# A change to a kernel

A Trainium2 kernel in raw Bass. Each change is traced through the code before it is run; then its result is given, and at the end why.

## The reference

~~~python
import numpy as np
import jax
import jax.numpy as jnp
def _softmax(x, axis=-1):
    return jax.nn.softmax(x, axis=axis)
def _gelu(x):
    return jax.nn.gelu(x, approximate=True)
def _silu(x):
    return jax.nn.silu(x)
def _sigmoid(x):
    return jax.nn.sigmoid(x)
def _layernorm(x, axis=-1, eps=1e-05):
    m = jnp.mean(x, axis=axis, keepdims=True)
    v = jnp.var(x, axis=axis, keepdims=True)
    return (x - m) / jnp.sqrt(v + eps)
def _scatter_add(tgt, idx, src, axis=0):
    return tgt.at[idx].add(src)
def _segment_sum(src, seg, n):
    return jax.ops.segment_sum(src, seg, n)
kernel_name = 'mk_xattn_ffn_d1_seqx_r2_228e2e'
def setup_inputs(seed: int=0):
    np.random.seed(seed)
    _w = jnp.asarray
    def _rec_inputs():
        import jax
        import jax.numpy as jnp
        _rk = jax.random.key(seed)
        x = -0.000125 + 0.9999 * jax.random.normal(jax.random.fold_in(_rk, 1), (8, 1024, 1024), jnp.float32)
        _lenS = 1024 - jax.random.randint(jax.random.fold_in(_rk, 7), (8,), 0, max(1, 1024 // 4) + 1, jnp.int32)
        _lenS2 = 64 - jax.random.randint(jax.random.fold_in(_rk, 8), (8,), 0, max(1, 64 // 4) + 1, jnp.int32)
        _ctx_2048P = jax.random.normal(jax.random.fold_in(_rk, 11), (8, 16, 1024), jnp.float32)
        _ctx_2048c = jax.random.dirichlet(jax.random.fold_in(_rk, 511), 0.3 * jnp.ones((16,), jnp.float32), (8, 64))
        _ctx_2048t = jnp.einsum('bsk,bkd->bsd', _ctx_2048c, _ctx_2048P)
        _ctx_2048t = _ctx_2048t * jax.lax.rsqrt(jnp.mean(jnp.square(_ctx_2048t)) + 1e-12) * 0.953939
        ctx_2048 = -0.000514642 + 1.00011 * (_ctx_2048t + 0.3 * jax.random.normal(jax.random.fold_in(_rk, 611), (8, 64, 1024), jnp.float32))
        _validS = jnp.arange(1024)[None, :] < _lenS[:, None]
        _validS2 = jnp.arange(64)[None, :] < _lenS2[:, None]
        _causal = jnp.tril(jnp.ones((1024, 1024), dtype=bool))
        mask_BxS2_bk0 = jnp.logical_not(jnp.broadcast_to(_validS2[:, :], (8, 64)))
        return (x, ctx_2048, mask_BxS2_bk0)
    x, ctx_2048, mask_BxS2_bk0 = _rec_inputs()
    def _L0_xattn_setup():
        import jax, jax.numpy as jnp
        import numpy as np
        key = jax.random.key(seed)
        k1, k2, k3 = jax.random.split(key, 3)
        B, S, D, M = (8, 1024, 1024, 128)
        hidden_states = jax.random.normal(k1, (B, S, D), dtype=jnp.float32)
        memory_tokens = jax.random.normal(k2, (B, M, D), dtype=jnp.float32)
        memory_mask = jax.random.randint(k3, (B, M), 0, 2).astype(jnp.bool_)
        return {'hidden_states': hidden_states, 'memory_tokens': memory_tokens, 'memory_mask': memory_mask}
    _L0_xattn_all = _L0_xattn_setup()
    _L0_xattn_in = {k: v for k, v in _L0_xattn_all.items() if k in ()}
    del _L0_xattn_all
    def _L0_ffn_setup():
        import jax, jax.numpy as jnp
        import numpy as np
        NUM_EXPERTS = 8
        RANK = 16
        TOP_K = 2
        SCALING = 32.0 / RANK
        IN_F = 1024
        OUT_F = 1024
        key = jax.random.key(seed)
        k1, k2, k3, k4, k5 = jax.random.split(key, 5)
        B, T = (4, 1024)
        x = jax.random.normal(k1, (B, T, IN_F), dtype=jnp.float32)
        bound_w = 1.0 / np.sqrt(IN_F)
        weight = jax.random.uniform(k2, (OUT_F, IN_F), jnp.float32, -bound_w, bound_w)
        lora_A = jax.random.uniform(k3, (NUM_EXPERTS, RANK, IN_F), jnp.float32, -bound_w, bound_w)
        lora_B = 0.02 * jax.random.normal(k4, (NUM_EXPERTS, OUT_F, RANK), dtype=jnp.float32)
        router_w = jax.random.uniform(k5, (NUM_EXPERTS, IN_F), jnp.float32, -bound_w, bound_w)
        return {'x': x, 'weight': weight, 'lora_A': lora_A, 'lora_B': lora_B, 'router_w': router_w}
    _L0_ffn_all = _L0_ffn_setup()
    _L0_ffn_in = {k: v for k, v in _L0_ffn_all.items() if k in ('weight', 'lora_A', 'lora_B', 'router_w')}
    del _L0_ffn_all
    return {'x': x, 'ctx_2048': ctx_2048, 'mask_BxS2_bk0': mask_BxS2_bk0, 'L0_ffn_weight': _L0_ffn_in['weight'], 'L0_ffn_lora_A': _L0_ffn_in['lora_A'], 'L0_ffn_lora_B': _L0_ffn_in['lora_B'], 'L0_ffn_router_w': _L0_ffn_in['router_w']}
def reference(x, ctx_2048, mask_BxS2_bk0, L0_ffn_weight, L0_ffn_lora_A, L0_ffn_lora_B, L0_ffn_router_w):
    import jax
    import jax.numpy as jnp
    def _L0_xattn_ref(hidden_states, memory_tokens, memory_mask):
        import jax, jax.numpy as jnp
        import numpy as np
        B, S, D = hidden_states.shape
        scale = 1.0 / jnp.sqrt(jnp.asarray(D, hidden_states.dtype))
        scores = jnp.einsum('bsd,bmd->bsm', hidden_states, memory_tokens) * scale
        neg_inf = jnp.asarray(-1e+30, scores.dtype)
        scores = jnp.where(memory_mask[:, None, :], scores, neg_inf)
        attn = jax.nn.softmax(scores, axis=-1)
        readout = jnp.einsum('bsm,bmd->bsd', attn, memory_tokens)
        valid_b = jnp.any(memory_mask, axis=-1)
        out = jnp.where(valid_b[:, None, None], readout, jnp.zeros_like(readout))
        return out
    def _L0_ffn_ref(x, weight, lora_A, lora_B, router_w):
        import jax, jax.numpy as jnp
        import numpy as np
        NUM_EXPERTS = 8
        RANK = 16
        TOP_K = 2
        SCALING = 32.0 / RANK
        IN_F = 1024
        OUT_F = 1024
        B, T, D = x.shape
        N = B * T
        base = jnp.einsum('btd,od->bto', x, weight)
        logits = jnp.einsum('btd,ed->bte', x, router_w)
        probs = jax.nn.softmax(logits, axis=-1)
        topk_vals, topk_idx = jax.lax.top_k(probs, TOP_K)
        topk_vals = topk_vals / topk_vals.sum(axis=-1, keepdims=True)
        w_dense = jnp.zeros((N, NUM_EXPERTS), dtype=x.dtype).at[jnp.arange(N)[:, None], topk_idx.reshape(N, TOP_K)].set(topk_vals.reshape(N, TOP_K))
        x_flat = x.reshape(N, D)
        Ax = jnp.einsum('nd,erd->ner', x_flat, lora_A)
        expert_out = jnp.einsum('ner,ne,eor->no', Ax, w_dense, lora_B) * SCALING
        return base + expert_out.reshape(B, T, OUT_F)
    x = x + _L0_xattn_ref(_layernorm(x, axis=-1), ctx_2048, mask_BxS2_bk0)
    x = x + _L0_ffn_ref(_layernorm(x, axis=-1), L0_ffn_weight, L0_ffn_lora_A, L0_ffn_lora_B, L0_ffn_router_w)
    return x
_drawn_inputs = setup_inputs
def setup_inputs(seed=0):
    import zlib
    import numpy as np
    out = dict(_drawn_inputs(seed))
    spreads = {}
    factors = {}
    for name, (base, spread) in spreads.items():
        noise = np.random.default_rng([zlib.crc32(name.encode()), seed]).standard_normal(out[name].shape)
        drawn = base * np.exp(spread * noise) if base else spread * noise
        out[name] = jnp.asarray(drawn.astype(out[name].dtype))
    for name, factor in factors.items():
        out[name] = (out[name] * factor).astype(out[name].dtype)
    return out
~~~

## The kernel

This version passes the check below. Parts that the changes do not touch are left out, as marked.

~~~python
import concourse.bass as bass
from concourse import mybir
from contextlib import ExitStack
def xattn_lora_moe_kernel(
    nc: bass.Bass,
    x_in: bass.AP,
    xT_in: bass.AP,
    ctx_in: bass.AP,
    mask_in: bass.AP,
    wT_in: bass.AP,
    bT_in: bass.AP,
    out: bass.AP,
):
# ... lines 14 to 20 left out
    P = 128
    NT, _, D = x_in.shape
    NB, M, _ = ctx_in.shape
    ER, O = bT_in.shape
    WC = wT_in.shape[2]
    LR = WC - O
    E = LR - ER
    R = ER // E
    C = D // P
    HC = C // 2
    H = 512
# ... lines 32 to 37 stand in the diff
    MASKED = 1e30
    assert D == 2 * H and O == 2 * H and M * 2 == P and ER == P and TPB % XS == 0
    SIDE = WC // 6 * 2
    W0 = O - 2 * SIDE
    GROUPS = [(0, W0 + LR), (W0 + LR, SIDE), (W0 + LR + SIDE, SIDE)]
    OUTS = [(0, W0), (W0, SIDE), (W0 + SIDE, SIDE)]
    G = len(GROUPS)
    WPARTS = 4
    CP = C // WPARTS
    def count(tile, per, more=0):
        b, j = tile
        return b * (TPB * per) + (j * per + more)
    def after(tile, n):
        return (tile[0], tile[1] + n)
    def exists(tile):
        return not isinstance(tile[0], int) or tile[0] * TPB + tile[1] < NT
    def slot(tile):
        return tile[1] % XS
    def pairs(tile, per, more=0):
        b, j = tile
        return b * (TPB // 2 * per) + (j // 2 * per + more)
    stack = ExitStack()
    with stack:
        def sb(name, shape, dt=f32):
            return stack.enter_context(nc.sbuf_tensor(name, shape, dt))
        def ps(name, shape):
            return stack.enter_context(nc.psum_tensor(name, shape, f32))
        def sem(name):
            return stack.enter_context(nc.semaphore(name))
        w_hi = sb("w_hi", [P, C, WC], f32r)
        w_lo = sb("w_lo", [P, C, WC], f32r)
        b_hi = sb("b_hi", [P, O], f32r)
        b_lo = sb("b_lo", [P, O], f32r)
        w_raw = [sb(f"w_raw{i}", [P, C, GROUPS[0][1]]) for i in range(2)]
        b_raw = sb("b_raw", [P, O])
        ctxT = sb("ctxT", [P, C, 2 * M], f32r)
        ctx_hi = sb("ctx_hi", [P, D], f32r)
        ctx_lo = sb("ctx_lo", [P, D], f32r)
        ctx_raw = sb("ctx_raw", [P, D])
        ctx_centred = sb("ctx_centred", [P, D])
        ctx_stats = sb("ctx_stats", [P, 12])
        ctx_mean_var = sb("ctx_mean_var", [P, 2])
        mask_raw = sb("mask_raw", [P, M], u8)
        mask_f = sb("mask_f", [P, M])
# ... lines 82 to 92 stand in the diff
        iota8 = sb("iota8", [P, E])
        neg_half = sb("neg_half", [P, 1])
        stats1 = sb("stats1", [P, 12])
        mean_var1 = sb("mean_var1", [P, 2])
        var_eps1 = sb("var_eps1", [P, 1])
        rstd1 = sb("rstd1", [P, 1])
        stats2 = sb("stats2", [P, 12])
# ... lines 100 to 105 stand in the diff
        e_all = sb("e_all", [P, M])
        e_split = sb("e_split", [P, 2 * M], f32r)
        e_sum = sb("e_sum", [P, 1])
        e_inv = sb("e_inv", [P, 1])
        e_scale = sb("e_scale", [P, 1])
        eT = sb("eT", [P, P], f32r)
# ... lines 112 to 115 left out
        gate_den = sb("gate_den", [P, 1])
        gate_inv = sb("gate_inv", [P, 1])
        gate = sb("gate", [P, 2])
        gate_a = sb("gate_a", [P, E])
        gate_b = sb("gate_b", [P, E])
        w_dense = sb("w_dense", [P, E])
# ... lines 122 to 134 stand in the diff
            return t[:, i * HC:(i + 1) * HC, :].rearrange("p c n -> p (c n)")
        def both_rows(t, i):
            return half(t, i).rearrange("p (c k m) -> p c k m", c=HC, k=2)[:, :, 0, :]
        def c_half(t, i):
            return t[:, i * HC:(i + 1) * HC, :]
        def w_columns(t, g):
            c0, n = GROUPS[g]
# ... lines 142 to 144 left out
        def raw_part(g, r):
            return w_raw[g % 2][:, r * CP:(r + 1) * CP, 0:GROUPS[g][1]]
# ... lines 147 to 150 left out
        w_loaded = [sem(f"w_loaded{g}") for g in range(G)]
# ... lines 152 to 155 left out
        w_hi_done = [sem(f"w_hi_done{g}") for g in range(G)]
        w_split = [sem(f"w_split{g}") for g in range(G)]
# ... lines 158 to 160 left out
        ctxT_done = sem("ctxT_done")
        ctxT_hi_done = sem("ctxT_hi_done")
        ctxT_split = sem("ctxT_split")
# ... lines 164 to 173 left out
        softmax_step = sem("softmax_step")
        exp_done = sem("exp_done")
        e_split_done = sem("e_split_done")
        eT_done = sem("eT_done")
        eT_copied = sem("eT_copied")
        readout_done = sem("readout_done")
# ... lines 180 to 185 stand in the diff
        x2T_split = sem("x2T_split")
        lr_done = sem("lr_done")
        router_step = sem("router_step")
        gate_exp_done = sem("gate_exp_done")
        h_done = sem("h_done")
        hT_done = sem("hT_done")
# ... lines 192 to 198 stand in the diff
            engine.wait_ge(w_hi_done[g], r + 1)
            engine.tensor_tensor(w_part(w_lo, g, r), raw_part(g, r), w_part(w_hi, g, r).bitcast(f32),
                                 ALU.subtract).then_inc(w_split[g], 1)
        @block.sync
        def _(sp):
            def load_x(tile):
                b, j = tile
                sp.dma_start(x[:, slot(tile), :], x_in[b * TPB + j]).then_inc(x_loaded[slot(tile)], 16)
            def load_xT(tile):
                b, j = tile
                k = j // 2 % 2
                sp.dma_start(xT_raw[:, k], xT_in[b * (TPB // 2) + j // 2]).then_inc(xT_loaded[k], 16)
            def load_ctx(b):
                sp.dma_start(ctx_raw[0:M, :], ctx_in[b]).then_inc(ctx_loaded[0], 16)
                sp.dma_start(ctx_raw[M:P, :], ctx_in[b]).then_inc(ctx_loaded[1], 16)
                sp.dma_start(mask_raw[:, :], mask_in[b].partition_broadcast(P)).then_inc(ctx_loaded[2], 16)
            def load_w(g):
                c0, n = GROUPS[g]
# ... lines 217 to 229 left out
            def step(tile):
                b, j = tile
                if j % 2 == 0 and exists(after(tile, 4)):
                    sp.wait_ge(xT_split, pairs(tile, 2, 2))
                    load_xT(after(tile, 4))
                sp.wait_ge(out_done, count(tile, G, FREE + G))
                sp.dma_start(out[b * TPB + j], x[:, slot(tile), :]).then_inc(stored[slot(tile)], 16)
                if exists(after(tile, XS)):
                    sp.wait_ge(stored[slot(tile)], b * (16 * TPB // XS) + 16 * (j // XS + 1))
                    load_x(after(tile, XS))
                if j == 0 and exists((b, TPB)):
# ... lines 241 to 243 left out
            with sp.Fori(0, NB - 1) as b:
                for j in range(TPB):
                    step((b, j))
            for j in range(TPB):
# ... lines 248 to 251 left out
        def _(pool):
            pool.memset(ident[:, :], 0.0).then_inc(ident_zeroed, 1)
            pool.wait_ge(ident_zeroed, 1)
            pool.affine_select(out=ident[:, :], in_=ident[:, :], compare_op=ALU.not_equal, fill=1.0,
                               base=0, pattern=[[-1, P]], channel_multiplier=1).then_inc(constants_ready, 1)
            for e in range(E):
                pool.memset(iota8[:, e:e + 1], float(e)).then_inc(constants_ready, 1)
            pool.memset(gate_num[:, 0:1], 1.0).then_inc(constants_ready, 1)
            pool.memset(neg_half[:, :], -0.5).then_inc(constants_ready, 1)
            pool.wait_ge(constants_ready, E + 3)
            def rstd(tile, var_eps, out_, steps, done):
                pool.wait_ge(steps, count(tile, 4, 4))
                pool.tensor_tensor(out_[:, :], var_eps[:, :], neg_half[:, :], ALU.pow).then_inc(done, 1)
            def norm1(tile):
# ... lines 266 to 271 stand in the diff
                if exists(after(tile, 1)):
                    norm2(after(tile, 1))
            norm1((0, 0))
            norm2((0, 0))
            norm1((0, 1))
            for r in range(WPARTS):
                w_low(pool, G - 1, r)
            with pool.Fori(0, NB - 1) as b:
                for j in range(TPB):
                    step((b, j))
            for j in range(TPB):
                step((NB - 1, j))
        @block.scalar
        def _(act):
# ... lines 286 to 292 stand in the diff
                act.wait_ge(readout_done, count((b, 0), 2))
                act.copy(ctx_hi[:, :], ctx_raw[:, :]).then_inc(ctx_hi_done, 1)
            def xT_high(tile, i):
                b, j = tile
                k = j // 2 % 2
                act.wait_ge(xT_loaded[k], b * (16 * TPB // 4) + 16 * (j // 4 + 1))
                act.wait_ge(sT_done, pairs(tile, 1))
                act.copy(c_half(xT_hi, i), c_half(xT_raw[:, k], i)).then_inc(xT_hi_done, 1)
            def sT_copy(tile):
                act.wait_ge(sT_done, pairs(tile, 1, 1))
                act.wait_ge(scores_done, count(tile, 1))
                act.copy(sT[:, :], s_ps[:, 0:T2]).then_inc(sT_copied, 1)
            def softmax_exp(tile):
                act.wait_ge(softmax_step, count(tile, 5, 3))
                act.wait_ge(e_split_done, count(tile, 1))
                act.wait_ge(x1_done, count(tile, 2))
                act.wait_ge(eT_done, count(tile, 1))
                act.activation(e_all[:, :], s_all[:, :], ACT.Exp, bias=neg_max[:, :],
                               accum_out=e_sum[:, :]).then_inc(exp_done, 1)
                act.activation(e_split[:, 0:M], s_all[:, :], ACT.Exp, bias=neg_max[:, :]).then_inc(exp_done, 1)
            def eT_copy(tile):
# ... lines 314 to 338 stand in the diff
                    eT_copy(nxt)
# ... lines 340 to 352 stand in the diff
            ctxT_high(0)
            xT_high((0, 0), 1)
            w_high(0, 0)
            w_high(0, 1)
            sT_copy((0, 0))
            w_high(0, 2)
            softmax_exp((0, 0))
            w_high(0, 3)
# ... lines 361 to 367 stand in the diff
            act.wait_ge(b_loaded, 16)
            act.copy(b_hi[:, :], b_raw[:, :]).then_inc(b_hi_done, 1)
            with act.Fori(0, NB - 1) as b:
                for j in range(TPB):
                    step((b, j))
            for j in range(TPB):
                step((NB - 1, j))
        @block.vector
        def _(dve):
            def mask(b):
                dve.wait_ge(ctx_loaded[2], b * 16 + 16)
                dve.tensor_copy(mask_f[:, :], mask_raw[:, :]).then_inc(mask_step, 1)
                dve.wait_ge(mask_step, b * 3 + 1)
                dve.tensor_scalar(mask_bias[:, :], mask_f[:, :], -1.0, MASKED, ALU.add, ALU.mult)\
                   .then_inc(mask_step, 1)
                dve.reduce_max(any_valid[:, :], mask_f[:, :], AX.X).then_inc(mask_step, 1)
            def ctx_centre(b):
                dve.wait_ge(ctx_loaded[0], b * 16 + 16)
                dve.wait_ge(ctx_loaded[1], b * 16 + 16)
                for i in range(2):
                    dve.bn_stats(ctx_stats[:, 6 * i:6 * i + 6], half(ctx_raw, i)).then_inc(ctx_step, 1)
                dve.wait_ge(ctx_step, b * 4 + 2)
                dve.sem_inc(waits_alone, 1)
                dve.bn_aggr(ctx_mean_var[:, :], ctx_stats[:, :]).then_inc(ctx_step, 1)
                dve.wait_ge(ctx_step, b * 4 + 3)
                dve.tensor_scalar(ctx_centred[:, :], ctx_raw[:, :], ctx_mean_var[:, 0:1], None, ALU.subtract)\
                   .then_inc(ctx_step, 1)
            def ctxT_low(b):
# ... lines 396 to 402 stand in the diff
                dve.tensor_tensor(ctx_lo[:, :], ctx_raw[:, :], ctx_hi[:, :].bitcast(f32),
                                  ALU.subtract).then_inc(ctx_split, 1)
            def norm_stats(tile, stats, mean_var, var_eps, steps, times):
                for i in range(2):
                    dve.bn_stats(stats[:, 6 * i:6 * i + 6], half(x[:, slot(tile), :], i)).then_inc(steps, 1)
# ... lines 408 to 411 left out
                dve.tensor_scalar(var_eps[:, :], mean_var[:, 1:2], EPS, times, ALU.add, ALU.mult).then_inc(steps, 1)
            def norm1_stats(tile):
                b, j = tile
                dve.wait_ge(x_loaded[slot(tile)], b * (16 * TPB // XS) + 16 * (j // XS + 1))
                norm_stats(tile, stats1, mean_var1, var_eps1, ln1_step, SCALE ** -2)
            def xT_low(tile, i):
                dve.wait_ge(xT_hi_done, pairs(tile, 2, i + 1))
                dve.tensor_tensor(c_half(xT_lo, i), c_half(xT_raw[:, tile[1] // 2 % 2], i),
                                  c_half(xT_hi, i).bitcast(f32), ALU.subtract).then_inc(xT_split, 1)
            def softmax_scores(tile):
                b, j = tile
                if j % TPB == 0:
                    dve.wait_ge(mask_step, b * 3 + (j // TPB * 3 + 3))
                dve.wait_ge(rstd1_done, count(tile, 1, 1))
                dve.wait_ge(scores_done, count(tile, 1, 1))
                dve.scalar_tensor_tensor(out=s_part[:, :], in0=st_ps[:, M:2 * M], scalar=rstd1[:, :],
                                         in1=mask_bias[:, :], op0=ALU.mult, op1=ALU.add).then_inc(softmax_step, 1)
                dve.wait_ge(softmax_step, count(tile, 5, 1))
                dve.scalar_tensor_tensor(out=s_all[:, :], in0=st_ps[:, 0:M], scalar=rstd1[:, :],
                                         in1=s_part[:, :], op0=ALU.mult, op1=ALU.add).then_inc(softmax_step, 1)
                dve.wait_ge(softmax_step, count(tile, 5, 2))
                dve.tensor_reduce(out=neg_max[:, :], in_=s_all[:, :], axis=AX.X, op=ALU.max,
                                  negate=True).then_inc(softmax_step, 1)
            def softmax_split(tile):
                dve.wait_ge(exp_done, count(tile, 2, 2))
                dve.tensor_tensor(e_split[:, M:2 * M], e_all[:, :], e_split[:, 0:M].bitcast(f32),
                                  ALU.subtract).then_inc(e_split_done, 1)
                dve.reciprocal(e_inv[:, :], e_sum[:, :]).then_inc(softmax_step, 1)
                dve.wait_ge(softmax_step, count(tile, 5, 4))
                dve.tensor_tensor(e_scale[:, :], e_inv[:, :], any_valid[:, :], ALU.mult).then_inc(softmax_step, 1)
            def add_readout(tile):
                dve.wait_ge(softmax_step, count(tile, 5, 5))
                for i in range(2):
                    xh = half(x[:, slot(tile), :], i)
                    dve.wait_ge(readout_done, count(tile, 2, i + 1))
                    dve.scalar_tensor_tensor(out=xh, in0=half(ro_ps, i), scalar=e_scale[:, :], in1=xh,
                                             op0=ALU.mult, op1=ALU.add).then_inc(x1_done, 1)
# ... lines 449 to 467 stand in the diff
                dve.wait_ge(router_step, count(tile, 9, 1))
                dve.sem_inc(waits_alone, 1)
                dve.max_index(top8_at[:, :], top8[:, :], logits).then_inc(router_step, 1)
                dve.wait_ge(router_step, count(tile, 9, 2))
                dve.tensor_copy(top2_at[:, :], top8_at[:, 0:2]).then_inc(router_step, 1)
            def router_gate(tile):
# ... lines 474 to 478 left out
                dve.tensor_scalar(gate[:, :], gate_num[:, :], gate_inv[:, :], SCALING, ALU.mult, ALU.mult)\
                   .then_inc(router_step, 1)
                dve.wait_ge(router_step, count(tile, 9, 6))
                dve.tensor_scalar(gate_a[:, :], iota8[:, :], top2_at[:, 0:1], gate[:, 0:1], ALU.is_equal, ALU.mult)\
                   .then_inc(router_step, 1)
                dve.tensor_scalar(gate_b[:, :], iota8[:, :], top2_at[:, 1:2], gate[:, 1:2], ALU.is_equal, ALU.mult)\
                   .then_inc(router_step, 1)
                dve.wait_ge(router_step, count(tile, 9, 8))
# ... lines 487 to 533 stand in the diff
            ctx_centre(0)
            xT_low((0, 0), 0)
            ctxT_low(0)
            xT_low((0, 0), 1)
            ctx_low(0)
            mask(0)
            norm1_stats((0, 0))
            w_low(dve, 0, 0)
            softmax_scores((0, 0))
            w_low(dve, 0, 1)
            softmax_split((0, 0))
            w_low(dve, 0, 2)
            w_low(dve, 0, 3)
# ... lines 547 to 554 stand in the diff
                w_low(dve, 1, r)
            dve.wait_ge(b_hi_done, 1)
            dve.tensor_tensor(b_lo[:, :], b_raw[:, :], b_hi[:, :].bitcast(f32), ALU.subtract).then_inc(b_split, 1)
            with dve.Fori(0, NB - 1) as b:
                for j in range(TPB):
                    step((b, j))
            for j in range(TPB):
                step((NB - 1, j))
        @block.tensor
        def _(pe):
            def three(out_, a_hi, a_lo, w_h, w_l, start, stop, again=False):
                pe.matmul(out_, a_hi, w_h, start=start, stop=False, skip_group_check=again)
                pe.matmul(out_, a_hi, w_l, start=False, stop=False, skip_group_check=again)
                return pe.matmul(out_, a_lo, w_h, start=False, stop=stop, skip_group_check=again)
            def transposes(ps_, src, done):
                for c in range(C):
                    mm = pe.transpose(ps_[:, c * P:(c + 1) * P], src[:, c * P:(c + 1) * P], ident[:, :])
                    if c % HC == HC - 1:
# ... lines 573 to 579 stand in the diff
                    pe.wait_ge(ctxT_split, b * 2 + (j // TPB * 2 + 2))
                pe.wait_ge(xT_split, pairs(tile, 2, 2))
                for c in range(C):
                    pe.matmul(s_ps[:, 0:T2], ctxT[:, c, :], xT_hi[:, c, :], start=(c == 0), stop=False)
                    mm = pe.matmul(s_ps[:, 0:T2], ctxT[:, c, :], xT_lo[:, c, :], start=False, stop=(c == C - 1))
                mm.then_inc(sT_done, 1)
            def scores(tile):
                k = tile[1] % 2
                pe.wait_ge(sT_copied, pairs(tile, 1, 1))
                pe.wait_ge(x1_done, count(tile, 2))
                pe.transpose(st_ps, sT[:, k * P:(k + 1) * P], ident[:, :]).then_inc(scores_done, 1)
            def e_transpose(tile):
                pe.wait_ge(e_split_done, count(tile, 1, 1))
                pe.transpose(et_ps, e_split[:, :].bitcast(f32), ident[:, :]).then_inc(eT_done, 1)
            def readout(tile):
                b, j = tile
                if j % TPB == 0:
                    pe.wait_ge(ctx_split, b + j // TPB + 1)
                pe.wait_ge(eT_copied, count(tile, 1, 1))
                for i in range(2):
# ... lines 600 to 666 stand in the diff
            for j in range(TPB):
                step((NB - 1, j))
def kernel(x, ctx_2048, mask_BxS2_bk0, L0_ffn_weight, L0_ffn_lora_A, L0_ffn_lora_B, L0_ffn_router_w):
    import numpy as np
    import concourse.bacc as bacc
    from concourse import mybir as mb
    from concourse.bass_utils import run_bass_kernel_spmd
    P = 128
    def by_contraction(a):
        n, d = a.shape
        return np.ascontiguousarray(a.T.reshape(d // P, P, n).transpose(1, 0, 2))
    x, ctx, mask = np.asarray(x), np.asarray(ctx_2048), np.asarray(mask_BxS2_bk0)
    weight, lora_a, lora_b, router = (
        np.asarray(a) for a in (L0_ffn_weight, L0_ffn_lora_A, L0_ffn_lora_B, L0_ffn_router_w))
    B, S, D = x.shape
    E, R, _ = lora_a.shape
    O = weight.shape[0]
    w0 = O - 2 * ((O + E * R + E) // 6 * 2)
    arrays = {
        "x": np.ascontiguousarray(x.reshape(B * S // P, P, D)),
        "xT": np.stack([by_contraction(rows) for rows in x.reshape(B * S // (2 * P), 2 * P, D)]),
        "ctx": np.ascontiguousarray(ctx),
        "mask": np.ascontiguousarray(mask),
        "wT": by_contraction(np.concatenate([weight[:w0], lora_a.reshape(E * R, D), router, weight[w0:]])),
        "bT": np.ascontiguousarray(lora_b.transpose(0, 2, 1).reshape(E * R, O)),
    }
    nc = bacc.Bacc("TRN2", target_bir_lowering=False, num_devices=1)
    args = [nc.dram_tensor(f"in_{n}", a.shape, mb.dt.from_np(a.dtype), kind="ExternalInput").ap()
            for n, a in arrays.items()]
    out = nc.dram_tensor("out", (B * S // P, P, O), mb.dt.float32, kind="ExternalOutput").ap()
    xattn_lora_moe_kernel(nc, *args, out)
    r = run_bass_kernel_spmd(nc, [{f"in_{n}": a for n, a in arrays.items()}], core_ids=[0])
    return r.results[0]["out"].reshape(B, S, O)
~~~

## The check

Each version is built for the chip and then run in the instruction-level simulator with its race detector on. The run must end, and the outputs must be finite and agree with the reference within bounds. A version can fail by a data race, a semaphore race, a deadlock, NaN or inf, wrong values, a read of memory that it has not written, or a refusal by the build. The simulator fills memory that was never written with NaN and refuses most reads of bytes that still belong to an earlier tile. The race detector takes semaphore waits and drains, with what follows from them, as order. Queue order serves between TensorE's matmuls and transposes, except in the row-tile case below; on another engine it does not order a compute instruction's write after an earlier compute instruction's read, whatever the distance. It also counts as data races, when nothing orders them, two engines on one PSUM bank and 32-partition quadrant, reads included; two matmuls from different row tiles of one tiling mode into one bank and quadrant; and two Pool instructions in which different Q7 cores both read or both write the same 16 partitions, the cores being counted from each operand's start partition. A wait on an engine's compute instruction covers its earlier compute instructions. Most reads of SBUF or PSUM bytes last written under another tensor's name are refused, padding included.

## Change 1, to the kernel above

~~~diff
--- before.py
+++ after.py
@@ -32,6 +32,8 @@
     TPB = NT // NB
     T2 = 2 * P
     XS = 4
+    Q = 4
+    QP = P // Q
     EPS = 1e-5
     SCALING = 2.0
     SCALE = float(D) ** -0.5
@@ -82,11 +84,12 @@
         mask_bias = sb("mask_bias", [P, M])
         any_valid = sb("any_valid", [P, 1])
         x = sb("x", [P, XS, D])
-        xn2 = sb("xn2", [P, D])
+        xn2 = sb("xn2", [P, Q, D // Q])
         xT_raw = sb("xT_raw", [P, 2, C, T2])
         xT_hi = sb("xT_hi", [P, C, T2], f32r)
         xT_lo = sb("xT_lo", [P, C, T2], f32r)
         sT = sb("sT", [P, T2])
+        x2T = sb("x2T", [P, C, P])
         xT2_hi = sb("xT2_hi", [P, 2, C, P], f32r)
         xT2_lo = sb("xT2_lo", [P, 2, C, P], f32r)
         ident = sb("ident", [P, P])
@@ -100,6 +103,8 @@
         mean_var2 = sb("mean_var2", [P, 2])
         var_eps2 = sb("var_eps2", [P, 1])
         rstd2 = sb("rstd2", [P, 1])
+        neg_mean2 = sb("neg_mean2", [P, 1])
+        shift2 = sb("shift2", [P, 1])
         s_part = sb("s_part", [P, M])
         s_all = sb("s_all", [P, M])
         neg_max = sb("neg_max", [P, 1])
@@ -122,13 +127,16 @@
         h = sb("h", [P, ER])
         hT_hi = sb("hT_hi", [P, P], f32r)
         hT_lo = sb("hT_lo", [P, P], f32r)
-        base_ps = [ps(f"base_ps{g}", [P, H]) for g in range(G)]
+        base_ps = [[ps(f"base_ps{g}_{k}", [P, H]) for k in range(2 if g == 0 else 1)] for g in range(G)]
         s_ps = ps("s_ps", [P, H])
+        h_ps = ps("h_ps", [P, H])
         ro_ps = ps("ro_ps", [P, D])
-        tp_ps = ps("tp_ps", [P, D])
         st_ps = ro_ps[:, 0:2 * M]
         et_ps = ro_ps[:, H:H + P]
-        lr_ps = base_ps[0][:, W0:W0 + LR]
+        def base_bank(tile, g):
+            return base_ps[g][tile[1] % len(base_ps[g])]
+        def lr_ps(tile):
+            return base_bank(tile, 0)[:, W0:W0 + LR]
         def half(t, i):
             return t[:, i * H:(i + 1) * H]
         def chunks(t, i):
@@ -180,6 +188,8 @@
         x1_done = sem("x1_done")
         ln2_step = sem("ln2_step")
         rstd2_done = sem("rstd2_done")
+        neg_mean2_done = sem("neg_mean2_done")
+        shift2_done = sem("shift2_done")
         xn2_done = sem("xn2_done")
         x2T_done = sem("x2T_done")
         x2T_hi_done = sem("x2T_hi_done")
@@ -192,7 +202,7 @@
         hT_hi_done = sem("hT_hi_done")
         hT_split = sem("hT_split")
         base_done = sem("base_done")
-        FREE = G
+        FREE = 2 * G
         out_done = sem("out_done")
         block = stack.enter_context(nc.Block())
         def w_low(engine, g, r):
@@ -266,6 +276,9 @@
                 rstd(tile, var_eps1, rstd1, ln1_step, rstd1_done)
             def norm2(tile):
                 rstd(tile, var_eps2, rstd2, ln2_step, rstd2_done)
+                pool.wait_ge(neg_mean2_done, count(tile, 1, 1))
+                pool.wait_ge(rstd2_done, count(tile, 1, 1))
+                pool.tensor_tensor(shift2[:, :], neg_mean2[:, :], rstd2[:, :], ALU.mult).then_inc(shift2_done, 1)
             def step(tile):
                 if exists(after(tile, 2)):
                     norm1(after(tile, 2))
@@ -286,7 +299,7 @@
             def ctxT_high(b):
                 for i in range(2):
                     act.wait_ge(ctxT_done, b * 2 + i + 1)
-                    act.copy(ctxT[:, i * HC:(i + 1) * HC, 0:M], both_rows(tp_ps, i)).then_inc(ctxT_hi_done, 1)
+                    act.copy(ctxT[:, i * HC:(i + 1) * HC, 0:M], both_rows(ro_ps, i)).then_inc(ctxT_hi_done, 1)
             def ctx_high(b):
                 act.wait_ge(ctx_loaded[0], b * 16 + 16)
                 act.wait_ge(ctx_loaded[1], b * 16 + 16)
@@ -314,25 +327,30 @@
                 act.wait_ge(eT_done, count(tile, 1, 1))
                 act.wait_ge(readout_done, count(tile, 2))
                 act.copy(eT[:, :], et_ps).then_inc(eT_copied, 1)
+            def norm2(tile, g):
+                rows = slice(g * QP, (g + 1) * QP)
+                if g == 0:
+                    act.wait_ge(shift2_done, count(tile, 1, 1))
+                for a in range(Q):
+                    act.activation(xn2[a * QP:(a + 1) * QP, g, :], x[rows, slot(tile), a * (D // Q):(a + 1) * (D // Q)],
+                                   ACT.Identity, bias=shift2[rows, :], scale=rstd2[rows, :]).then_inc(xn2_done, 1)
             def x2T_high(tile):
+                act.wait_ge(x2T_done, count(tile, Q, Q))
                 for i in range(2):
-                    act.wait_ge(x2T_done, count(tile, 2, i + 1))
-                    act.copy(chunks(xT2_hi[:, tile[1] % 2], i), half(tp_ps, i)).then_inc(x2T_hi_done, 1)
+                    act.copy(chunks(xT2_hi[:, tile[1] % 2], i), chunks(x2T, i)).then_inc(x2T_hi_done, 1)
             def gate_exp(tile):
                 act.wait_ge(router_step, count(tile, 9, 1))
                 act.activation(gate_num[:, 1:2], top8[:, 0:1], ACT.Exp, bias=top8[:, 1:2],
                                scale=-1.0).then_inc(gate_exp_done, 1)
             def hT_high(tile):
                 act.wait_ge(hT_done, count(tile, 1, 1))
-                act.copy(hT_hi[:, :], s_ps[:, 0:P]).then_inc(hT_hi_done, 1)
+                act.copy(hT_hi[:, :], h_ps[:, 0:P]).then_inc(hT_hi_done, 1)
             def w_high(g, r):
                 act.wait_ge(w_loaded[g], 16)
                 act.copy(w_part(w_hi, g, r), raw_part(g, r)).then_inc(w_hi_done[g], 1)
             def step(tile):
                 b, j = tile
                 nxt, nxt2 = after(tile, 1), after(tile, 2)
-                if exists(nxt):
-                    softmax_exp(nxt)
                 if exists(after(tile, 2 + j % 2)):
                     xT_high(after(tile, 2 + j % 2), 1 - j % 2)
                 if exists(nxt):
@@ -340,13 +358,20 @@
                 gate_exp(tile)
                 if j == TPB - 3 and exists((b, TPB)):
                     ctxT_high(b + 1)
-                hT_high(tile)
                 if exists(nxt):
+                    for g in range(Q):
+                        norm2(nxt, g)
+                        if g == Q - 2 and j % 2 == 0 and exists(nxt2):
+                            sT_copy(nxt2)
+                        if g == Q - 2:
+                            hT_high(tile)
                     x2T_high(nxt)
+                else:
+                    hT_high(tile)
+                if exists(nxt2):
+                    softmax_exp(nxt2)
                 if j == TPB - 2 and exists((b, TPB)):
                     ctx_high(b + 1)
-                if j % 2 == 0 and exists(nxt2):
-                    sT_copy(nxt2)
             act.wait_ge(constants_ready, E + 3)
             ctx_high(0)
             xT_high((0, 0), 0)
@@ -361,7 +386,10 @@
             eT_copy((0, 0))
             for r in range(WPARTS):
                 w_high(1, r)
+            for g in range(Q):
+                norm2((0, 0), g)
             x2T_high((0, 0))
+            softmax_exp((0, 1))
             xT_high((0, 2), 0)
             for r in range(WPARTS):
                 w_high(2, r)
@@ -396,7 +424,7 @@
                 for i in range(2):
                     c = slice(i * HC, (i + 1) * HC)
                     dve.wait_ge(ctxT_hi_done, b * 2 + i + 1)
-                    dve.tensor_tensor(ctxT[:, c, M:2 * M], both_rows(tp_ps, i), ctxT[:, c, 0:M].bitcast(f32),
+                    dve.tensor_tensor(ctxT[:, c, M:2 * M], both_rows(ro_ps, i), ctxT[:, c, 0:M].bitcast(f32),
                                       ALU.subtract).then_inc(ctxT_split, 1)
             def ctx_low(b):
                 dve.wait_ge(ctx_hi_done, b + 1)
@@ -449,19 +477,20 @@
             def norm2_stats(tile):
                 dve.wait_ge(x1_done, count(tile, 2, 2))
                 norm_stats(tile, stats2, mean_var2, var_eps2, ln2_step, 1.0)
-            def norm2(tile):
-                dve.wait_ge(rstd2_done, count(tile, 1, 1))
-                dve.wait_ge(x2T_done, count(tile, 2))
-                dve.tensor_scalar(xn2[:, :], x[:, slot(tile), :], mean_var2[:, 0:1], rstd2[:, :],
-                                  ALU.subtract, ALU.mult).then_inc(xn2_done, 1)
+                dve.tensor_scalar(neg_mean2[:, :], mean_var2[:, 0:1], -1.0, None, ALU.mult).then_inc(neg_mean2_done, 1)
+            def x2_transposes(tile):
+                for g in range(Q):
+                    dve.wait_ge(xn2_done, count(tile, Q * Q, Q * (g + 1)))
+                    dve.transpose(x2T[:, :, g * QP:(g + 1) * QP], xn2[:, g, :].rearrange("p (c n) -> p c n", n=QP))\
+                       .then_inc(x2T_done, 1)
             def x2T_low(tile):
                 k = tile[1] % 2
                 for i in range(2):
                     dve.wait_ge(x2T_hi_done, count(tile, 2, i + 1))
-                    dve.tensor_tensor(chunks(xT2_lo[:, k], i), half(tp_ps, i), chunks(xT2_hi[:, k], i).bitcast(f32),
+                    dve.tensor_tensor(chunks(xT2_lo[:, k], i), chunks(x2T, i), chunks(xT2_hi[:, k], i).bitcast(f32),
                                       ALU.subtract).then_inc(x2T_split, 1)
             def router_top(tile):
-                logits = lr_ps[:, ER:LR]
+                logits = lr_ps(tile)[:, ER:LR]
                 dve.wait_ge(lr_done, count(tile, 1, 1))
                 dve.sem_inc(waits_alone, 1)
                 dve.max(top8[:, :], logits).then_inc(router_step, 1)
@@ -487,47 +516,48 @@
                 dve.tensor_tensor(w_dense[:, :], gate_a[:, :], gate_b[:, :], ALU.add).then_inc(router_step, 1)
                 dve.wait_ge(router_step, count(tile, 9, 9))
                 dve.tensor_tensor(h[:, :].rearrange("p (e r) -> p e r", r=R),
-                                  lr_ps[:, 0:ER].rearrange("p (e r) -> p e r", r=R),
+                                  lr_ps(tile)[:, 0:ER].rearrange("p (e r) -> p e r", r=R),
                                   w_dense[:, :].unsqueeze(2).to_broadcast([P, E, R]),
                                   ALU.mult).then_inc(h_done, 1)
             def hT_low(tile):
                 dve.wait_ge(hT_hi_done, count(tile, 1, 1))
-                dve.tensor_tensor(hT_lo[:, :], s_ps[:, 0:P], hT_hi[:, :].bitcast(f32),
+                dve.tensor_tensor(hT_lo[:, :], h_ps[:, 0:P], hT_hi[:, :].bitcast(f32),
                                   ALU.subtract).then_inc(hT_split, 1)
             def add_base(tile, g):
                 o0, n = OUTS[g]
                 xg = x[:, slot(tile), o0:o0 + n]
                 dve.wait_ge(base_done, count(tile, G, g + 1))
-                dve.tensor_tensor(xg, base_ps[g][:, 0:n], xg, ALU.add).then_inc(out_done, 1)
+                dve.tensor_tensor(xg, base_bank(tile, g)[:, 0:n], xg, ALU.add).then_inc(out_done, 1)
             def step(tile):
                 b, j = tile
                 nxt, nxt2 = after(tile, 1), after(tile, 2)
                 if exists(nxt):
-                    softmax_scores(nxt)
+                    softmax_split(nxt)
                 if exists(nxt2):
                     norm1_stats(nxt2)
-                if exists(nxt):
-                    softmax_split(nxt)
                 if exists(after(tile, 2 + j % 2)):
                     xT_low(after(tile, 2 + j % 2), 1 - j % 2)
                 router_top(tile)
+                if exists(nxt):
+                    add_readout(nxt)
+                    norm2_stats(nxt)
                 router_gate(tile)
+                if j == TPB - 4 and exists((b, TPB)):
+                    ctx_centre(b + 1)
                 if j == TPB - 3 and exists((b, TPB)):
                     ctxT_low(b + 1)
                 if exists(nxt):
-                    add_readout(nxt)
-                    norm2_stats(nxt)
+                    x2_transposes(nxt)
                 hT_low(tile)
-                if exists(nxt):
-                    norm2(nxt)
-                if j == TPB - 4 and exists((b, TPB)):
-                    ctx_centre(b + 1)
+                if j == TPB - 2 and exists((b, TPB)):
+                    mask(b + 1)
+                if exists(nxt2):
+                    softmax_scores(nxt2)
                 if exists(nxt):
                     x2T_low(nxt)
                 for g in range(G):
                     if g == G - 1 and j == TPB - 2 and exists((b, TPB)):
                         ctx_low(b + 1)
-                        mask(b + 1)
                     add_base(tile, g)
             dve.sem_inc(out_done, FREE)
             dve.wait_ge(constants_ready, E + 3)
@@ -547,8 +577,9 @@
             add_readout((0, 0))
             norm2_stats((0, 0))
             norm1_stats((0, 1))
-            norm2((0, 0))
             w_low(dve, 1, 0)
+            x2_transposes((0, 0))
+            softmax_scores((0, 1))
             x2T_low((0, 0))
             xT_low((0, 2), 0)
             for r in range(1, WPARTS):
@@ -573,7 +604,7 @@
                         mm.then_inc(done, 1)
             def ctx_transposes(b):
                 pe.wait_ge(ctx_step, b * 4 + 4)
-                transposes(tp_ps, ctx_centred, ctxT_done)
+                transposes(ro_ps, ctx_centred, ctxT_done)
             def pair_scores(tile):
                 b, j = tile
                 if j % TPB == 0:
@@ -600,67 +631,62 @@
                     pe.matmul(half(ro_ps, i), eT[:, :], half(ctx_hi, i), start=True, stop=False)
                     pe.matmul(half(ro_ps, i), eT[:, :], half(ctx_lo, i), start=False, stop=True)\
                       .then_inc(readout_done, 1)
-            def x2_transposes(tile):
-                pe.wait_ge(xn2_done, count(tile, 1, 1))
-                pe.wait_ge(x2T_split, count(tile, 2))
-                transposes(tp_ps, xn2, x2T_done)
             def base(tile, g, chunks_):
                 k = tile[1] % 2
-                ps_ = base_ps[g][:, 0:GROUPS[g][1]]
+                ps_ = base_bank(tile, g)[:, 0:GROUPS[g][1]]
                 if chunks_[0] == 0:
                     if tile[1] == 0:
                         pe.wait_ge(w_split[g], WPARTS)
-                    pe.wait_ge(out_done, count(tile, G, g + 1))
+                    pe.wait_ge(out_done, count(tile, G, FREE - len(base_ps[g]) * G + g + 1))
                 for c in chunks_:
+                    if g == 0 and c % HC == 0:
+                        pe.wait_ge(x2T_split, count(tile, 2, c // HC + 1))
                     mm = three(ps_, xT2_hi[:, k, c, :], xT2_lo[:, k, c, :], w_columns(w_hi, g)[:, c, :],
                                w_columns(w_lo, g)[:, c, :], c == 0, g == 0 and c == C - 1)
                 if g == 0 and c == C - 1:
                     mm.then_inc(lr_done, 1)
             def h_transpose(tile):
                 pe.wait_ge(h_done, count(tile, 1, 1))
-                pe.transpose(s_ps[:, 0:P], h[:, :], ident[:, :]).then_inc(hT_done, 1)
+                pe.transpose(h_ps[:, 0:P], h[:, :], ident[:, :]).then_inc(hT_done, 1)
             def lora_second(tile, g):
                 o0, n = OUTS[g]
                 if tile[1] == 0:
                     pe.wait_ge(b_split, 1)
                 pe.wait_ge(hT_split, count(tile, 1, 1))
-                three(base_ps[g][:, 0:n], hT_hi[:, :], hT_lo[:, :], b_hi[:, o0:o0 + n], b_lo[:, o0:o0 + n],
+                three(base_bank(tile, g)[:, 0:n], hT_hi[:, :], hT_lo[:, :], b_hi[:, o0:o0 + n], b_lo[:, o0:o0 + n],
                       False, True, again=(g == 0)).then_inc(base_done, 1)
             def step(tile):
                 b, j = tile
                 nxt, nxt2 = after(tile, 1), after(tile, 2)
-                if exists(nxt):
-                    scores(nxt)
-                pe.wait_ge(x2T_split, count(tile, 2, 2))
-                base(tile, 0, range(C))
+                base(tile, 0, range(HC))
                 if exists(nxt):
                     e_transpose(nxt)
-                base(tile, 1, range(3))
-                if j == TPB - 3 and exists((b, TPB)):
-                    ctx_transposes(b + 1)
+                base(tile, 0, range(HC, C))
                 if exists(nxt):
                     readout(nxt)
-                base(tile, 1, range(3, C))
+                base(tile, 1, range(C))
+                if j == TPB - 3 and exists((b, TPB)):
+                    pe.wait_ge(x1_done, count(nxt, 2, 2))
+                    ctx_transposes(b + 1)
+                if j % 2 == 0 and exists(nxt2):
+                    pair_scores(nxt2)
+                base(tile, 2, range(3))
                 h_transpose(tile)
-                base(tile, 2, range(6))
-                if exists(nxt):
+                base(tile, 2, range(3, 6))
+                if exists(nxt2):
                     if j == TPB - 3 and exists((b, TPB)):
                         pe.wait_ge(ctxT_split, b * 2 + 4)
-                    x2_transposes(nxt)
-                lora_second(tile, 0)
-                lora_second(tile, 1)
-                if j % 2 == 0 and exists(nxt2):
-                    pair_scores(nxt2)
+                    scores(nxt2)
                 base(tile, 2, range(6, C))
-                lora_second(tile, 2)
+                for g in range(G):
+                    lora_second(tile, g)
             pe.wait_ge(constants_ready, E + 3)
             ctx_transposes(0)
             pair_scores((0, 0))
             scores((0, 0))
             e_transpose((0, 0))
             readout((0, 0))
-            pe.wait_ge(ctxT_split, 2)
-            x2_transposes((0, 0))
+            scores((0, 1))
             with pe.Fori(0, NB - 1) as b:
                 for j in range(TPB):
                     step((b, j))
~~~

### Trace

1. The hunks in diff order.
   - Constants: Q = 4, QP = 32.
   - Buffers: xn2 becomes [128, 4, 256]; x2T [128, 8, 128], neg_mean2 and shift2 are new.
   - PSUM: base_ps[0] gets two banks, h_ps is new, tp_ps goes; lr_ps becomes a function of the tile.
   - Semaphores: neg_mean2_done and shift2_done are new; FREE goes from 3 to 6.
   - Pool: norm2 also makes shift2.
   - ACT: ctxT_high reads ro_ps; norm2 moves here as 16 quadrant activations; x2T_high reads x2T; hT_high reads h_ps; the step is reordered.
   - DVE: x2_transposes replaces the normalise; ctxT_low, x2T_low and hT_low change source; the step and prologue are reordered.
   - PE: x2_transposes goes; ctx_transposes writes ro_ps; base and lora pick a bank; scores run two tiles ahead.
   - The host function has no hunk.

2. PSUM space. base_ps takes 2+1+1, s_ps 1, h_ps 1, ro_ps 2: 8 banks, exactly the number per partition.

3. SBUF space, bytes per partition. w_hi+w_lo 74240, b_hi+b_lo 8192, w_raw 24832, b_raw 4096, ctxT 4096, four ctx buffers 16384, x 16384, xn2 4096, xT_raw 16384, xT_hi+xT_lo 16384, sT 1024, x2T 4096, xT2 pair 16384, ident 512: 207104. The named smaller buffers, with about 80 for the four left-out lines, add about 4344, giving 211448. The limit is about 208 KiB, about 212,800. Rounding the small tensors up to 32 bytes adds about 600. It fits.

4. Base bank counts. Increments run 6 + 3u + g + 1 for tile u. For g=0 the PE waits 3t + (6-6+1) = 3t+1, which is tile t-2's add_base, the last user of that bank: 6+3(t-2)+1. For g=1 it waits 3t+5, which is tile t-1. The store waits FREE+G, so 3t+9, tile t's third. All agree.

5. Does shift2 race? Pool waits neg_mean2_done t+1 and rstd2_done t+1. DVE rewrites neg_mean2 in norm2_stats(t+1), after x2_transposes(t) waited for all 16 of xn2_done(t), which follow shift2_done(t). Pool rewrites rstd2 and shift2 only after ln2_step(t+1), which on DVE also comes after x2_transposes(t). Closed.

6. Are xn2 and x2T overwritten early? ACT's norm2(t+1) waits shift2_done(t+1), behind neg_mean2_done(t+1), which DVE issues after its transposes of t. DVE rewrites x2T for t+1 after router_top(t) waited lr_done(t); PE gave that after `pe.wait_ge(x2T_split, ...)`, so x2T_low(t) had finished reading, and x2T_hi_done(t) covers ACT. xT2_hi slot (t+1)%2 was last read by base(t-1,2); DVE waited base_done(t-1) in add_base before the transposes. Closed.

7. ro_ps now carries st_ps and readout half 0 in one bank, et_ps and half 1 in the other, and the ctx transposes in both.
   - scores(t+2) waits x1_done 2(t+2), so add_readout(t+1) is over.
   - readout(t+2) waits eT_copied, behind the softmax that read st_ps.
   - At j = TPB-3 the PE waits x1_done of nxt before ctx_transposes, and ctxT_split b*2+4 before scores(nxt2). ACT reads each half before DVE does, by ctxT_hi_done.
   - In the prologue pair_scores((0,0)) waits ctxT_split 2 before scores((0,0)).
   No bank conflict shows.

8. s_ps and h_ps. pair_scores of the next pair follows scores(t), which waited sT_copied. h_transpose(t+1) follows h_done(t+1), later on DVE than hT_low(t). The moved mask(b+1) overwrites mask_bias after the last tile's softmax_scores and any_valid after add_readout waited softmax_step 5,5. Closed.

9. Is there a cycle between queues? In step t DVE reaches x2_transposes(nxt), whose g=3 part needs ACT past sT_copy(nxt2) and hT_high(t). Those need PE's pair_scores(nxt2) and h_transpose(t). pair_scores needs xT_low, earlier on DVE; h_transpose needs h_done, set by router_gate before the transposes. At j = TPB-3 PE's ctx_transposes needs x1_done(nxt), set earlier on DVE; ctxT_low then needs ACT's ctxT_high, ahead of norm2. scores(nxt2) needs sT_copied and ctxT_split, both given by then; softmax_scores(nxt2), x2T_low and the loras follow. In the prologue softmax_scores((0,1)) needs Pool's norm1((0,1)), which follows norm2((0,0)). At the last tile ACT takes the else branch to hT_high. No cycle.

10. Operand forms. Each activation has 32 partitions with x, bias and scale on the same rows and output at a multiple of 32. The Trainium skill gives the VectorE transpose as SBUF to SBUF in 32×32 blocks with both dims divisible by 32; 128 and 256 are. It does not say whether the strided 3-D output is taken by the builder; nothing printed speaks against it.

11. What does x2T hold? The activation writes xn2[32a+i, g, f] from x[32g+i, 256a+f], since the source columns are `a * (D // Q):(a + 1) * (D // Q)`. The transpose splits f into (c n) with n = 32 and swaps i and n inside each block. So x2T[32a+n, c, 32g+i] = normalised x[32g+i, 256a+32c+n]. Tokens are right: column 32g+i is token 32g+i. Partition 32a+n, chunk c holds feature 256a+32c+n.

12. What do the weights hold? `by_contraction` does `a.T.reshape(d // P, P, n).transpose(1, 0, 2)`, so wT[p, c] is feature 128c+p. The removed code transposed `src[:, c * P:(c + 1) * P]` into chunk c, so partition p of chunk c was feature 128c+p as well. Try p=0, c=1: x2T has feature 32, the weights have 128. Try p=32, c=0: 256 against 32. Only a few positions agree, such as p=0, c=0.

13. Could anything realign them? load_w has left-out lines, but they have no hunk, and the passing version paired those same weights with chunk order 128c+p. x2T_high and x2T_low copy chunk to chunk, and base multiplies `xT2_hi[:, k, c, :]` with `w_columns(w_hi, g)[:, c, :]`. A different block order within the transpose would not help: a 32×32 block stays in its partition quadrant, and quadrant 0 holds features 0-255, while the weights' quadrant 0 holds 0-31, 128-159, 256-287 and so on. The contraction pairs x features with other features' weights.

14. The effect. The base product, the router logits and the LoRA first product all use this pairing. Logits change, so the top-2 experts change too. The values stay finite, since every input is finite and layer-normalised. The base term has a spread of about 0.6 (1024 products with weights uniform within 1/32), so the error is of the term's own size in every tile.

15. Forecast. Order, banks, counts and space close in steps 2 to 9. The feature-order mismatch of steps 11 to 13 is certain on every schedule and surfaces only at the comparison, as finite wrong numbers. The remaining doubt is a builder refusal of the transpose's form, which no printed line supports.

Verdict before the run: it gives wrong values (chance of passing: 4 in 100).

### Result

The version gave wrong values.

~~~text
output 0 (8, 1024, 1024): relative error 5.966e-01 (under 2e-2 is asked for); farthest at (0, 54, 54): -0.7243840098381042 for 16.288236618041992
~~~

## Trying a fix

Steps 11 to 13 found it: x2T pairs feature 256a+32c+n with weights of feature 128c+32a+n. The relative error 5.966e-01, farthest at (0, 54, 54) with -0.7243840098381042 for 16.288236618041992, is that finite mismatch. The repair tried here is to gather features 128c+32a+n into xn2.

~~~diff
--- before.py
+++ after.py
@@ -333,5 +333,6 @@
                     act.wait_ge(shift2_done, count(tile, 1, 1))
                 for a in range(Q):
-                    act.activation(xn2[a * QP:(a + 1) * QP, g, :], x[rows, slot(tile), a * (D // Q):(a + 1) * (D // Q)],
+                    act.activation(xn2[a * QP:(a + 1) * QP, g, :].rearrange("p (c n) -> p c n", n=QP),
+                                   x[rows, slot(tile), :].rearrange("p (c a n) -> p c a n", a=Q, n=QP)[:, :, a, :],
                                    ACT.Identity, bias=shift2[rows, :], scale=rstd2[rows, :]).then_inc(xn2_done, 1)
             def x2T_high(tile):
~~~

Each activation now takes 8 runs of 32 columns, so xn2[32a+i, g, 32c+n] holds x[32g+i, 128c+32a+n] and the block transpose yields feature 128c+32a+n, as in wT. Input and output are both 32 by 8 by 32. Instruction order, semaphore counts and space stay as they were, and the failing run already reached the comparison. The remaining risks are a refusal of the views and a second numeric fault hidden behind this one; both look small. Chance of passing: 95 in 100.

The patched version passed the check.

The pass confirms that gathering features 128c+32a+n in `norm2` realigns x2T with `wT`, in the simulator; the patched version was not run on a chip. It is a cure: the block transposes and every wait stay, and no order is added. It gives up only the contiguous 256-column source read, now 8 runs of 32. Reordering `wT` on the host, with a helper apart from `by_contraction`, which `xT` also uses, would be another place.

## Why change 1 failed

The deciding rule is that a contraction needs both operands in one feature order; it follows from `base`, which multiplies them chunk by chunk. The Trainium skill's page on VectorE supplies the 32×32 block limit. Before the change TensorE transposed `src[:, c * P:(c + 1) * P]` whole into chunk c, the order that `by_contraction` gives. A chip would compute the same wrong sums.

The trace in hindsight. Steps 11 to 13 decided it, and they hold. Step 12's "few positions" are those where 224a = 96c: (a, c) = (0, 0) and (3, 7), which is 64 of 1024 features.

Step 13 set aside the unprinted lines of load_w because no hunk touches them; the patched version passed with those lines as they were. Step 10's doubt is settled for the builder and simulator: the failing version built and ran to the comparison.

Step 14's spread of "about 0.6" does not explain the gap of about 17.01 at the farthest element. Likely x and the weight share random bits there, as `fold_in(_rk, 1)` and the second split key may coincide, which would make the reference's diagonal large; this was not tested.

To carry over. When a change alters how a matmul operand is laid out, as where a full 128×128 TensorE transpose is replaced by VectorE 32×32 block transposes, write out which feature lands on each partition and chunk, and compare it with the layout of the other matmul operand.
